# A change to a kernel

A Trainium2 kernel in Tile for eight cores. Each change is traced through the code before it is run; then its result is given, and at the end why.

## The inputs

From the reference program:

~~~python
kernel_name = 'mk_metaformer_d1_conv_nchw96_cbf418'
~~~

The reference program's inputs, by name, type and shape, before any split over the cores:

~~~text
x: bfloat16 [4, 96, 256, 256]
L0_conv_Wv: bfloat16 [96, 96]
L0_conv_bv: bfloat16 [96]
L0_conv_Wqk: bfloat16 [192, 96]
L0_conv_bqk: bfloat16 [192]
L0_conv_Wm1: bfloat16 [2, 256]
L0_conv_bm1: bfloat16 [256]
L0_conv_Wm2: bfloat16 [256, 3]
L0_conv_bm2: bfloat16 [3]
L0_conv_Wdw: bfloat16 [96, 1, 5, 5]
L0_conv_bdw: bfloat16 [96]
L0_conv_Wp: bfloat16 [96, 96]
L0_conv_bp: bfloat16 [96]
L0_ffn_W1: bfloat16 [384, 96]
L0_ffn_b1: bfloat16 [384]
L0_ffn_W2: bfloat16 [96, 384]
L0_ffn_b2: bfloat16 [96]
~~~

## The kernel

This version passes the check below.

~~~python
import numpy as np
import concourse.bass as bass
from concourse import mybir
from concourse.kernels.custom_comms.mesh import tile_mesh_allgather_device
from concourse.replica_groups import get_cc_xor_peer_info
BF = mybir.dt.bfloat16
F16 = mybir.dt.float16
F32 = mybir.dt.float32
I16 = mybir.dt.int16
I32 = mybir.dt.int32
ALU = mybir.AluOpType
ACT = mybir.ActivationFunctionType
AX = mybir.AxisListType
C = 96
HID = 384
NB = 16
T = 2048
SCALE = 32.0 ** -0.5
CHUNKS = [(s,) for s in range(16)]
EARLY = {"x", "sqa", "rb", "vc", "q", "k", "vt", "P", "am", "av", "ar", "at", "rf", "rbf", "Rb"}
BOUNDS = (float(np.exp(38.0)), float(np.exp(30.0)), 40.0)
MAGIC = 1.5 * 2.0 ** 31
def input_shard_spec():
    return {"x": (("core_a", "core_b"), None, None, None)}
def _consts():
    ident = np.eye(128, dtype=np.float32)
    d = -(np.arange(15) - 7).astype(np.float32)
    v = np.sign(d) * np.log1p(np.abs(d))
    rel = np.stack([np.repeat(v, 15), np.tile(v, 15)]).astype(np.float32)
    p = np.arange(128)
    my, mx, w2 = (p % 64) // 8, p % 8, p // 64
    n = np.arange(64)
    ny, nx = n // 8, n % 8
    same_c = ((mx[:, None] < 4) == (nx[None] < 4)) | (w2[:, None] == 0)
    same_r = (my[:, None] < 4) == (ny[None] < 4)
    sel = np.zeros((128, 16, 32), np.float32)
    for j in range(16):
        sel[p, j, 2 * j + w2] = 1.0
    flags = np.zeros((2, 128), np.float32)
    flags[1] = 1.0
    return ident, rel, same_c.astype(np.float32), (~same_r).astype(np.float32), sel, flags
def kernel(tc, ins, outs):
    nc = tc.nc
    out = outs[0]
    x = ins["x"]
    hh = nc.sync.partition_id() % 2
    hh = nc.sync.snap(hh)
    ident_c, rel_c, samec_c, diffr_c, sel_c, flags_c = _consts()
    d_ident = nc.inline_tensor(ident_c, name="c_ident")
    d_rel = nc.inline_tensor(rel_c, name="c_rel")
    d_samec = nc.inline_tensor(samec_c, name="c_samec")
    d_diffr = nc.inline_tensor(diffr_c, name="c_diffr")
    d_sel = nc.inline_tensor(sel_c.reshape(128, 512), name="c_sel")
    d_flags = nc.inline_tensor(flags_c, name="c_flags")
    from contextlib import ExitStack
    es = ExitStack()
    with es:
        cp = es.enter_context(tc.tile_pool(name="consts", bufs=1))
        pp = es.enter_context(tc.tile_pool(name="psum", bufs=1, space=bass.MemoryType.PSUM))
        dp = es.enter_context(tc.tile_pool(name="dram", bufs=1, space=bass.MemoryType.DRAM))
        def W(shape, dt, tag, bufs=1):
            return (pools.get("guarded") or (wpb if tag in EARLY else pools["late"])).tile(shape, dt, name=tag, tag=tag, bufs=bufs)
        def PS(tag=None, bufs=None, shape=(128, 512), dt=F32):
            n = int(np.prod(shape[1:]))
            v = pp.tile([128, 512 if dt == F32 else 1024], dt, name="bank", tag="bank", bufs=8)[:shape[0], :n]
            if len(shape) == 3:
                v = v.rearrange("p (a b) -> p a b", b=shape[2])
            return v
        ident = cp.tile([128, 128], BF, name="ident")
        idf16 = cp.tile([128, 128], F16, name="idf16")
        sel = cp.tile([128, 16, 32], BF, name="sel")
        flag = cp.tile([128, 1], F32, name="flag")
        nflag = cp.tile([128, 1], F32, name="nflag")
        ones = cp.tile([128, 1], BF, name="ones")
        pools = {}
        es2 = es.enter_context(ExitStack())
        wpb = es2.enter_context(tc.tile_pool(name="early", bufs=1))
        def load_rows(dst, i0, n):
            xi = x[0]
            if i0 + n <= 126:
                nc.sync.dma_start(dst, xi[:, bass.ds(hh * 128 + (2 + i0), n), :])
            elif i0 >= 126:
                nc.sync.dma_start(dst, xi[:, bass.ds(hh * (-128) + (128 + i0 - 126), n), :])
            else:
                k = 126 - i0
                load_rows(dst[:, 0:k], i0, k)
                load_rows(dst[:, k:n], 126, n - k)
        first_x = {}
        for s_ in range(2):
            first_x[s_] = W([C, T], BF, "x", 3)
            load_rows(first_x[s_][:].rearrange("c (r w) -> c r w", w=256), 2 + 8 * s_, 8)
        stage_pool = tc.tile_pool(name="stage", bufs=1)
        sp = stage_pool.__enter__()
        idst = sp.tile([128, 128], F32, name="idst")
        nc.sync.dma_start(idst[:], d_ident[:, :])
        nc.vector.tensor_copy(ident[:], idst[:])
        nc.vector.tensor_copy(idf16[:], idst[:])
        nc.vector.memset(ones[:], 1.0)
        nc.sync.dma_start(flag[:], d_flags[bass.ds(hh, 1), :].rearrange("a p -> p a"))
        nc.vector.tensor_scalar(nflag[:], flag[:], -1.0, 1.0, op0=ALU.mult, op1=ALU.add)
        gacc = cp.tile([128, NB, 6], F32, name="gacc")
        gmax = cp.tile([C, 64], F32, name="gmax")
        gval = cp.tile([128, 3], F32, name="gval")
        glim = cp.tile([128, 3], F32, name="glim")
        gbit = cp.tile([128, 3], BF, name="gbit")
        gmine = cp.tile([1, 16], F32, name="gmine")
        gall = cp.tile([1, 8, 16], F32, name="gall")
        gsum = cp.tile([1, 1], F32, name="gsum")
        gint = cp.tile([1, 1], I32, name="gint")
        nc.gpsimd.memset(gmax[:], 0.0)
        nc.gpsimd.memset(gval[:], 0.0)
        nc.gpsimd.memset(gmine[:], 0.0)
        for i, b in enumerate(BOUNDS):
            nc.gpsimd.memset(glim[:, i:i + 1], b)
        wT = {}
        for nm, key, bkey, r0 in (("q", "L0_conv_Wqk", "L0_conv_bqk", 0), ("k", "L0_conv_Wqk", "L0_conv_bqk", 96), ("v", "L0_conv_Wv", "L0_conv_bv", 0)):
            raw = sp.tile([C, C], BF, name="raw" + nm)
            nc.sync.dma_start(raw[:], ins[key][r0:r0 + C, :])
            s = sp.tile([C, 1], F32, name="rs" + nm)
            nc.vector.tensor_reduce(s[:], raw[:], AX.X, ALU.add)
            nc.vector.tensor_scalar(s[:], s[:], -1.0 / C, None, op0=ALU.mult)
            cen = sp.tile([C, C], F16, name="cen" + nm)
            nc.vector.tensor_scalar(cen[:], raw[:], s[:, 0:1], None, op0=ALU.add)
            ps = PS(shape=(C, C))
            nc.tensor.matmul(ps[:], cen[:], idf16[:C, :C], start=True, stop=True)
            w = cp.tile([128, C], F16, name="wT" + nm)
            nc.vector.memset(w[C:128, :], 0.0)
            nc.vector.tensor_copy(w[:C, :], ps[:])
            br = sp.tile([C + 1, C], BF, name="br" + nm)
            nc.sync.dma_start(br[C:C + 1, :], ins[bkey][r0:r0 + C].rearrange("(a o) -> a o", a=1))
            nc.vector.tensor_copy(w[C:C + 1, :], br[C:C + 1, :])
            wT[nm] = w
        rawp = sp.tile([C, C], BF, name="rawp")
        nc.sync.dma_start(rawp[:], ins["L0_conv_Wp"][:, :])
        ps = PS(shape=(C, C))
        nc.tensor.matmul(ps[:], rawp[:], ident[:C, :C], start=True, stop=True)
        wpT = cp.tile([128, C], BF, name="wpT")
        nc.vector.memset(wpT[C:128, :], 0.0)
        nc.vector.tensor_copy(wpT[:C, :], ps[:])
        bdw = sp.tile([C, 1], BF, name="bdw")
        nc.sync.dma_start(bdw[:], ins["L0_conv_bdw"][:].rearrange("(o a) -> o a", a=1))
        bpr = sp.tile([C, 1], BF, name="bpr")
        nc.sync.dma_start(bpr[:], ins["L0_conv_bp"][:].rearrange("(o a) -> o a", a=1))
        ps = PS(shape=(C, 1))
        nc.tensor.matmul(ps[:], wpT[:C, :], bdw[:], start=True, stop=True)
        cvec = cp.tile([C, 1], F32, name="cvec")
        nc.vector.tensor_tensor(cvec[:], ps[:], bpr[:], op=ALU.add)
        def q_mul_tile(dst_f16, src):
            nc.vector.tensor_copy(dst_f16, src)
            nc.vector.tensor_scalar(dst_f16.bitcast(I16), dst_f16.bitcast(I16), MAGIC, MAGIC, op0=ALU.add, op1=ALU.subtract)
        w1T = cp.tile([128, HID], F16, name="w1T")
        nc.vector.memset(w1T[C:128, :], 0.0)
        w2T = cp.tile([128, 3, C], F16, name="w2T")
        for i in range(3):
            r = sp.tile([128, C], BF, name="w1r%d" % i)
            nc.sync.dma_start(r[:], ins["L0_ffn_W1"][i * 128:(i + 1) * 128, :])
            rq = sp.tile([128, C], F16, name="w1q%d" % i)
            q_mul_tile(rq[:], r[:])
            ps = PS(shape=(C, 128), dt=F16)
            nc.tensor.transpose(ps[:], rq[:], idf16[:])
            nc.vector.tensor_copy(w1T[:C, i * 128:(i + 1) * 128], ps[:])
        r = sp.tile([C, HID], BF, name="w2r")
        nc.sync.dma_start(r[:], ins["L0_ffn_W2"][:, :])
        rq = sp.tile([C, HID], F16, name="w2q")
        q_mul_tile(rq[:], r[:])
        for i in range(3):
            ps = PS(shape=(128, C), dt=F16)
            nc.tensor.transpose(ps[:], rq[:, i * 128:(i + 1) * 128], idf16[:C, :C])
            nc.vector.tensor_copy(w2T[:, i, :], ps[:])
        b1 = cp.tile([128, 3], F32, name="b1")
        b2 = cp.tile([C, 1], F32, name="b2")
        b1r = sp.tile([128, 3], BF, name="b1r")
        nc.sync.dma_start(b1r[:], ins["L0_ffn_b1"][:].rearrange("(i p) -> p i", p=128))
        b1h = sp.tile([128, 4], F16, name="b1h")
        nc.vector.tensor_copy(b1h[:, 0:3], b1r[:])
        b2r = sp.tile([C, 1], BF, name="b2r")
        nc.sync.dma_start(b2r[:], ins["L0_ffn_b2"][:].rearrange("(p a) -> p a", a=1))
        nc.vector.tensor_copy(b1h[:C, 3:4], b2r[:])
        nc.vector.tensor_scalar(b1h[:, 0:3].bitcast(I16), b1h[:, 0:3].bitcast(I16), MAGIC, MAGIC, op0=ALU.add, op1=ALU.subtract)
        nc.vector.tensor_scalar(b1h[:C, 3:4].bitcast(I16), b1h[:C, 3:4].bitcast(I16), MAGIC, MAGIC, op0=ALU.add, op1=ALU.subtract)
        nc.vector.tensor_copy(b1[:], b1h[:, 0:3])
        nc.vector.tensor_copy(b2[:], b1h[:C, 3:4])
        relt = sp.tile([2, 225], F32, name="relt")
        nc.sync.dma_start(relt[:], d_rel[:, :])
        wm1r = sp.tile([2, 256], BF, name="wm1r")
        nc.sync.dma_start(wm1r[:], ins["L0_conv_Wm1"][:, :])
        wm1 = sp.tile([2, 256], F32, name="wm1")
        nc.vector.tensor_copy(wm1[:], wm1r[:])
        bm1r = sp.tile([128, 2], BF, name="bm1r")
        nc.sync.dma_start(bm1r[:], ins["L0_conv_bm1"][:].rearrange("(i p) -> p i", p=128))
        bm1 = sp.tile([128, 2], F32, name="bm1")
        nc.vector.tensor_copy(bm1[:], bm1r[:])
        wm2r = sp.tile([128, 2, 3], BF, name="wm2r")
        nc.sync.dma_start(wm2r[:], ins["L0_conv_Wm2"][:, :].rearrange("(i p) h -> p i h", p=128))
        wm2 = sp.tile([128, 2, 3], F16, name="wm2")
        nc.vector.tensor_copy(wm2[:], wm2r[:])
        bm2r = sp.tile([128, 3], BF, name="bm2r")
        nc.sync.dma_start(bm2r[:], ins["L0_conv_bm2"][:].partition_broadcast(128))
        hid = sp.tile([128, 2, 15, 15], F32, name="hid")
        for i in range(2):
            ps = PS(shape=(128, 225))
            nc.tensor.matmul(ps[:], wm1[:, i * 128:(i + 1) * 128], relt[:], start=True, stop=True)
            nc.scalar.activation(hid[:, i].rearrange("p a b -> p (a b)"), ps[:], ACT.Relu, bias=bm1[:, i:i + 1])
        h8 = sp.tile([128, 2, 2, 8, 15, 8], F16, name="h8")
        for b0 in range(8):
            nc.vector.tensor_copy(h8[:, 0, :, b0], hid[:, :, :, b0:b0 + 8])
            nc.vector.tensor_tensor(h8[:, 1, :, b0], hid[:, :, :, b0:b0 + 8], h8[:, 0, :, b0], op=ALU.subtract)
        mc = sp.tile([128, 64], F32, name="mc")
        mr_ = sp.tile([128, 64], F32, name="mr_")
        nc.sync.dma_start(mc[:], d_samec[:, :])
        nc.sync.dma_start(mr_[:], d_diffr[:, :])
        EB = cp.tile([128, 4, 3, 64], BF, name="EB")
        def bias_table():
            psb = PS(shape=(64, 64, 3))
            for n in range(64):
                ny, nx = n // 8, n % 8
                for i in range(4):
                    nc.tensor.matmul(psb[:, n, :], h8[:, i // 2, i % 2, 7 - nx, 7 - ny:15 - ny, :].rearrange("p a b -> p (a b)"), wm2[:, i % 2, :], start=(i == 0), stop=(i == 3))
            bsum = sp.tile([128, 64, 3], F32, name="bsum")
            nc.vector.tensor_tensor(bsum[:64], psb[:], bm2r[:64].unsqueeze(1).to_broadcast([64, 64, 3]), op=ALU.add)
            psb = PS(shape=(128, 64, 3))
            nc.tensor.matmul(psb[64:128].rearrange("p n h -> p (n h)"), idst[:64, :64], bsum[:64].rearrange("p n h -> p (n h)"), start=True, stop=True)
            nc.vector.tensor_copy(bsum[64:128], psb[64:128])
            bh = sp.tile([128, 3, 64], F32, name="bh")
            bt3 = sp.tile([128, 3, 64], F32, name="bt3")
            lbs = [sp.tile([128, 3, 64], F32, name="lb%d" % i) for i in range(3)]
            rowf = sp.tile([128, 64], F32, name="rowf")
            nc.vector.tensor_scalar(rowf[:], mr_[:], flag[:, 0:1], None, op0=ALU.mult)
            nc.vector.tensor_scalar(rowf[:], rowf[:], -1.0, 1.0, op0=ALU.mult, op1=ALU.add)
            nc.vector.tensor_copy(bh[:], bsum[:].rearrange("p n h -> p h n"))
            b3 = [128, 3, 64]
            nc.vector.tensor_reduce(gval[:, 2:3], bh[:].rearrange("p h n -> p (h n)"), AX.X, ALU.max)
            nc.gpsimd.dma_start(LBd[:, 0], bh[:])
            both = sp.tile([128, 64], F32, name="both")
            nc.vector.tensor_tensor(both[:], mc[:], rowf[:], op=ALU.mult)
            nc.scalar.activation(EB[:, 0].rearrange("p h n -> p (h n)"), bh[:].rearrange("p h n -> p (h n)"), ACT.Exp)
            for i, m_ in ((1, mc), (2, rowf), (3, both)):
                nc.vector.tensor_scalar(m_[:], m_[:], 100.0, -100.0, op0=ALU.mult, op1=ALU.add)
                bt3 = lbs[i - 1]
                nc.vector.tensor_tensor(bt3[:], bh[:], m_[:].unsqueeze(1).to_broadcast(b3), op=ALU.add)
                nc.gpsimd.dma_start(LBd[:, i], bt3[:])
                nc.scalar.activation(EB[:, i].rearrange("p h n -> p (h n)"), bt3[:].rearrange("p h n -> p (h n)"), ACT.Exp)
        sels = sp.tile([128, 16, 32], F32, name="sels")
        nc.sync.dma_start(sels[:].rearrange("p a b -> p (a b)"), d_sel[:, :])
        nc.vector.tensor_copy(sel[:], sels[:])
        wdr = sp.tile([C, 5, 5], BF, name="wdr")
        nc.sync.dma_start(wdr[:].rearrange("c a b -> c (a b)"), ins["L0_conv_Wdw"][:, 0, :, :].rearrange("c a b -> c (a b)"))
        Z = [dp.tile([C, 6, 20, 16, 2], BF, name="Zd%d" % i) for i in range(2)]
        def put_z(i, w):
            wi = sp.tile([C, 6, 20, 16, 2], BF, name="wi%d" % i)
            for pq in range(2):
                nc.vector.tensor_copy(wi[:, :, :, :, pq], w[:, pq:pq + 6])
            nc.sync.dma_start(Z[i][:].rearrange("c d r s q -> c (d r s q)"), wi[:].rearrange("c d r s q -> c (d r s q)"))
        wz = sp.tile([C, 7, 20, 16], BF, name="wz")
        wf = wz[:].rearrange("c d r s -> c d (r s)")
        nc.vector.memset(wz[:], 0.0)
        for dx in range(5):
            for dy in range(5):
                d = 5 - dx
                o = 16 * dy
                nc.vector.tensor_copy(wf[:, d, o:o + 15 * 17 + 1:17], wdr[:, dy, dx:dx + 1].to_broadcast([C, 16]))
        put_z(0, wz)
        CW = cp.tile([128, 3, 32, 128], BF, name="CWt")
        def load_cw(zt, r0, r1, g0=0, g1=32):
            for c_ in range(3):
                for par in range(2):
                    p0 = c_ * 40 + par
                    for t in range(3):
                        d = 3 - 2 * (t - 1) - par
                        m0 = c_ * 32
                        src = zt[:, d, r0:r1].rearrange("(g c) r s q -> c r g (s q)", c=3)[c_]
                        nc.sync.dma_start(CW[p0 + 2 * r0:p0 + 2 * r1 - 1:2, t, g0:g1, m0:m0 + 32], src[:, g0:g1])
        def late_taps():
            wl = sp.tile([C, 7, 20, 16], BF, name="wl")
            nc.vector.tensor_copy(wl[:].rearrange("c d r s -> c (d r s)"), wz[:].rearrange("c d r s -> c (d r s)"))
            for (r, s) in ((14, 10), (14, 11), (15, 11), (12, 12), (13, 12), (13, 13)):
                nc.vector.tensor_scalar(wl[:, :, r, s], wl[:, :, r, s], nflag[:C, 0:1], None, op0=ALU.mult)
            wfl = sp.tile([C, 5, 5], F32, name="wfl")
            nc.vector.tensor_scalar(wfl[:], wdr[:], flag[:C, 0:1], None, op0=ALU.mult)
            for (r, s, dy) in ((12, 10, 4), (11, 11, 4), (12, 11, 3), (15, 12, 1), (16, 12, 0), (15, 13, 0)):
                for dx in range(5):
                    d = 5 - dx
                    nc.vector.tensor_tensor(wl[:, d, r, s:s + 1], wl[:, d, r, s:s + 1], wfl[:, dy, dx:dx + 1], op=ALU.add)
            put_z(1, wl)
            stage_pool.__exit__(None, None, None)
            pools["late"] = es2.enter_context(tc.tile_pool(name="late", bufs=1, reuse_waits="tile"))
        LBd = dp.tile([128, 4, 3, 64], F32, name="LBd")
        Vd = dp.tile([C, 132, 2, 130], BF, name="Vd")
        CVd = [dp.tile([C, 16, 2, 128], BF, name="CVd%d" % u) for u in range(8)]
        r1d = [dp.tile([16, 128], F16, name="r1d%d" % s) for s in range(17)]
        r2d = [dp.tile([16, 128], F16, name="r2d%d" % s) for s in range(16)]
        Rd = [dp.tile([C, 64], BF, name="Rd%d" % s) for s in range(16)]
        every = [nc.dram_tensor("every%d" % c, [8, C, len(bs) * T], BF) for c, bs in enumerate(CHUNKS)]
        mhalf = cp.tile([128, 16], F32, name="mhalf")
        nc.vector.memset(mhalf[:], -0.5)
        xs_t = [cp.tile([128, T], F16, name="xs%d" % i) for i in range(2)]
        ao_t = [cp.tile([128, 8, 256], BF, name="ao%d" % i) for i in range(5)]
        cv_t = [cp.tile([128, 8, 2, 128], BF, name="cv%d" % i) for i in range(2)]
        xe = sp.tile([128, 1024], F16, name="xe")
        tt_t = [cp.tile([128, T], F16, name="tt%d" % i) for i in range(2)]
        ci_t = cp.tile([128, 32, 130], BF, name="ci")
        for t_ in xs_t + [xe]:
            nc.gpsimd.memset(t_[C:128, :].bitcast(F32), 0.0)
            nc.gpsimd.memset(t_[C:C + 1, :], 1.0)
        def clear_pads():
            nc.gpsimd.memset(CW[:].rearrange("p a b c -> p (a b c)").bitcast(F32), 0.0)
            nc.gpsimd.memset(ci_t[96:128].rearrange("p a b -> p (a b)").bitcast(F32), 0.0)
            for t_ in ao_t:
                nc.gpsimd.memset(t_[C:128].rearrange("p a b -> p (a b)").bitcast(F32), 0.0)
            for t_ in cv_t:
                nc.gpsimd.memset(t_[C:128].rearrange("p a b c -> p (a b c)").bitcast(F32), 0.0)
            for t_ in tt_t:
                nc.gpsimd.memset(t_[C:128, :].bitcast(F32), 0.0)
        cen = cp.tile([C, C], F16, name="cen")
        nc.vector.tensor_scalar(cen[:], idf16[:C, :C], 1.0 / C, None, op0=ALU.subtract)
        def evac(e, o, i):
            if e == "v":
                nc.vector.tensor_copy(o, i)
            else:
                nc.scalar.activation(o, i, ACT.Copy)
        class Stats:
            def __init__(self, xt, sq, nch, eps, dtile, tag):
                self.__dict__.update(xt=xt, sq=sq, nch=nch, eps=eps, dt=dtile, tag=tag)
            def mm(self):
                self.st = st = PS(shape=(128, 2, self.nch))
                for c in range(self.nch):
                    sl = slice(c * 128, (c + 1) * 128)
                    nc.tensor.matmul(st[:, 0, c:c + 1], self.xt[:, sl], ones[:C, :], start=True, stop=True)
                    nc.tensor.matmul(st[:, 1, c:c + 1], self.sq[:, sl], ones[:C, :], start=True, stop=True)
            def small(self):
                nch, tag, st = self.nch, self.tag, self.st
                m = W([128, 16], F32, tag + "m", 2)
                v = W([128, 16], F32, tag + "v", 2)
                self.rr = rr = W([128, 32], F16, tag + "r", 2)
                nc.vector.tensor_scalar(m[:, :nch], st[:, 0, :], 1.0 / C, None, op0=ALU.mult)
                nc.vector.tensor_tensor(v[:, :nch], m[:, :nch], m[:, :nch], op=ALU.mult)
                nc.vector.scalar_tensor_tensor(v[:, :nch], st[:, 1, :], 1.0 / C, v[:, :nch], op0=ALU.mult, op1=ALU.subtract)
                nc.vector.tensor_scalar(v[:, :nch], v[:, :nch], 0.0, self.eps, op0=ALU.max, op1=ALU.add)
                nc.gpsimd.tensor_tensor(rr[:, :nch], v[:, :nch], mhalf[:, :nch], op=ALU.pow)
            def fin(self):
                k = self.nch
                tp = PS(shape=(32, 128), dt=F16)
                nc.tensor.transpose(tp[:k, :], self.rr[:, :k], idf16[:])
                ts = W([32, 128], F16, self.tag + "t", 2)
                nc.vector.tensor_copy(ts[:k, :], tp[:k, :])
                nc.sync.dma_start(self.dt[0:k, :], ts[:k, :])
        def vtile():
            vc = W([C, 2216], BF, "vc", 1)
            def view(o):
                return vc[:, o:o + 2080].rearrange("c (r q i) -> c r q i", q=2, i=130)
            return vc, view
        def v_store(vc, view, n, dst_rows):
            nc.gpsimd.tensor_copy(view(0)[:, :n, :, 1:3], view(129)[:, :n, :, 0:2])
            v = view(0)
            nc.gpsimd.tensor_copy(v[:, :n, 0, 0:1], v[:, :n, 0, 2:3])
            nc.gpsimd.tensor_copy(v[:, :n, 1, 0:1], v[:, :n, 1, 1:2])
            nc.gpsimd.tensor_copy(v[:, :n, 0, 129:130], v[:, :n, 0, 128:129])
            nc.gpsimd.tensor_copy(v[:, :n, 1, 129:130], v[:, :n, 1, 127:128])
            for (i0, k0, m) in dst_rows:
                nc.gpsimd.dma_start(Vd[:, i0:i0 + m].rearrange("c r q i -> c (r q i)"), vc[:, k0 * 260:(k0 + m) * 260])
        class Ln1:
            def __init__(self, loads, nrows, dtile, xs):
                self.n = nrows * 256
                self.dt, self.xs, self.nrows = dtile, xs, nrows
                if "guarded" not in pools and loads[0][1] - 2 in (0, 8):
                    self.xt = first_x[(loads[0][1] - 2) // 8]
                    return
                self.xt = W([C, T], BF, "x", 3)
                xv = self.xt[:, :self.n].rearrange("c (r w) -> c r w", w=256)
                for (k, i0, m) in loads:
                    load_rows(xv[:, k:k + m], i0, m)
            def square(self):
                sq = W([C, T], BF, "sqa", 1)
                nc.gpsimd.tensor_tensor(sq[:, :self.n], self.xt[:, :self.n], self.xt[:, :self.n], op=ALU.mult)
                self.st = Stats(self.xt, sq, self.n // 128, 1e-6, self.dt, "a")
            def fin(self):
                self.st.fin()
                self.rb = rb = W([C, T], F16, "rb", 1) if self.nrows == 8 else sp.tile([C, 1024], F16, name="rbe")
                nch = self.n // 128
                nc.sync.dma_start(rb[:, :self.n], self.dt[0:nch, :].rearrange("a b -> (a b)").partition_broadcast(C))
            def apply(self):
                n = self.n
                x3 = self.xt[:, :n].rearrange("c (r w) -> c r w", w=256)
                r3 = self.rb[:, :n].rearrange("c (r w) -> c r w", w=256)
                o3 = self.xs[:C, :n].rearrange("c (w r x) -> c r w x", w=32, x=8)
                def win(a):
                    return a[:, :, 4:252].rearrange("c r (w x) -> c r w x", x=8)
                nc.vector.tensor_tensor(o3[:, :, 0:31, :], win(x3), win(r3), op=ALU.mult)
                nc.vector.tensor_tensor(o3[:, :, 31, 0:4], x3[:, :, 252:256], r3[:, :, 252:256], op=ALU.mult)
                nc.vector.tensor_tensor(o3[:, :, 31, 4:8], x3[:, :, 0:4], r3[:, :, 0:4], op=ALU.mult)
        class Edge(Ln1):
            def __init__(self):
                Ln1.__init__(self, ((0, 0, 2), (2, 130, 2)), 4, r1d[16], xe)
            def v(self):
                vc, view = vtile()
                for k in range(2):
                    ps = PS(shape=(C, 512))
                    nc.tensor.matmul(ps[:].rearrange("c (r w x) -> c r w x", r=2, x=8), wT["v"][:], self.xs[:, 0:1024].rearrange("c (w r x) -> c r w x", w=32, x=8)[:, 2 * k:2 * k + 2], start=True, stop=True)
                    evac("a", view(3)[:, 2 * k:2 * k + 2, :, 0:128].rearrange("c r q i -> c r i q"), ps[:].rearrange("c (r i q) -> c r i q", r=2, q=2))
                v_store(vc, view, 4, ((0, 0, 2), (130, 2, 2)))
        class Band(Ln1):
            def __init__(self, s):
                self.s = s
                self.qkt = [None, None]
                Ln1.__init__(self, ((0, 2 + 8 * s, 8),), 8, r1d[s], xs_t[s % 2])
            def qk(self, hf):
                qk = self.qkt[hf] = {}
                for nm in ("q", "k"):
                    t_ = W([C, 1024], BF, nm, 2)
                    for e in range(2):
                        ps = PS(shape=(C, 512))
                        nc.tensor.matmul(ps[:], wT[nm][:], self.xs[:, hf * 1024 + e * 512:hf * 1024 + (e + 1) * 512], start=True, stop=True)
                        evac("a", t_[:, e * 512:(e + 1) * 512], ps[:])
                        yield
                    qk[nm] = t_
            def vpoly(self):
                xw = self.xs[:].rearrange("c (w r x) -> c r w x", w=32, x=8)
                vc, view = vtile()
                for k in range(4):
                    ps = PS(shape=(C, 512))
                    nc.tensor.matmul(ps[:].rearrange("c (r w x) -> c r w x", r=2, x=8), wT["v"][:], xw[:, 2 * k:2 * k + 2], start=True, stop=True)
                    evac("a", view(3)[:, 2 * k:2 * k + 2, :, 0:128].rearrange("c r q i -> c r i q"), ps[:].rearrange("c (r i q) -> c r i q", r=2, q=2))
                    yield
                v_store(vc, view, 8, ((2 + 8 * self.s, 0, 8),))
            def vtok(self):
                self.vt = vt = W([128, 16, C], BF, "vt", 2)
                for j0 in range(0, 16, 5):
                    nj = min(5, 16 - j0)
                    ps = PS(shape=(128, 5, C))
                    for j in range(nj):
                        nc.tensor.matmul(ps[:, j, :], self.xs[:, (j0 + j) * 128:(j0 + j + 1) * 128], wT["v"][:], start=True, stop=True)
                    evac("v", vt[:, j0:j0 + nj, :], ps[:, :nj, :])
                    yield
            def scores(self, hf):
                if hf == 0:
                    self.P = W([128, 3, 16, 64], BF, "P", 2)
                P, qk = self.P, self.qkt[hf]
                sps = [PS("s", 3, shape=(128, 8, 64)) for _ in range(3)]
                for j in range(8):
                    if j == 4:
                        yield
                    for w2 in range(2):
                        c0 = (2 * j + w2) * 64
                        for h in range(3):
                            nc.tensor.matmul(sps[h][w2 * 64:(w2 + 1) * 64, j, :], qk["k"][32 * h:32 * h + 32, c0:c0 + 64],
                                             qk["q"][32 * h:32 * h + 32, c0:c0 + 64], start=True, stop=True)
                for h in range(3):
                    nc.scalar.activation(P[:, h, hf * 8:hf * 8 + 8, :], sps[h][:], ACT.Exp, scale=SCALE, accum_out=gacc[:, self.s, hf * 3 + h:hf * 3 + h + 1])
                    e0 = 2 if self.s == NB - 1 else 0
                    nj = 8 if hf == 0 else 7
                    p1 = P[:, h, hf * 8:hf * 8 + nj, :]
                    nc.vector.tensor_tensor(p1, p1, EB[:, e0, h, :].unsqueeze(1).to_broadcast([128, nj, 64]), op=ALU.mult)
                    if hf == 1:
                        p2 = P[:, h, 15, :]
                        nc.vector.tensor_tensor(p2, p2, EB[:, e0 + 1, h, :], op=ALU.mult)
                yield
            def sums(self):
                P, s = self.P, self.s
                Rp = PS("pv", 2, shape=(C, 64))
                for j in range(16):
                    for h in range(3):
                        nc.tensor.matmul(Rp[32 * h:32 * h + 32, :], sel[:, j, :], P[:, h, j, :], start=(j == 0), stop=(j == 15), tile_position=(0, 32 * h))
                rf = W([C, 64], F32, "rf", 2)
                nc.vector.reciprocal(rf[:], Rp[:])
                nc.vector.tensor_tensor(gmax[:], gmax[:], rf[:], op=ALU.max)
                rbf = W([C, 64], BF, "rbf", 2)
                nc.vector.tensor_copy(rbf[:], rf[:])
                nc.sync.dma_start(Rd[s][:, :], rbf[:])
                self.Rb = Rb = W([C, 32, 64], BF, "Rb", 2)
                nc.sync.dma_start(Rb[:].rearrange("p a b -> p (a b)"), Rd[s][:, :].rearrange("(h w) n -> h (w n)", h=3).unsqueeze(1).to_broadcast([3, 32, T]))
            def guarded_scores(self, hf):
                if hf == 0:
                    self.P = W([128, 3, 16, 64], BF, "P", 2)
                    self.Rb = W([C, 32, 64], BF, "Rb", 2)
                    nc.gpsimd.memset(self.Rb[:], 1.0)
                P, qk = self.P, self.qkt[hf]
                e0 = 2 if self.s == NB - 1 else 0
                for h in range(3):
                    ps = PS(shape=(128, 8, 64))
                    for j in range(8):
                        for w2 in range(2):
                            c0 = (2 * j + w2) * 64
                            nc.tensor.matmul(ps[w2 * 64:(w2 + 1) * 64, j, :], qk["q"][32 * h:32 * h + 32, c0:c0 + 64],
                                             qk["k"][32 * h:32 * h + 32, c0:c0 + 64], start=True, stop=True)
                    t_ = W([128, 8, 64], F32, "gt", 2)
                    for (j0, j1, e) in ((0, 8, e0),) if hf == 0 else ((0, 7, e0), (7, 8, e0 + 1)):
                        nc.vector.scalar_tensor_tensor(t_[:, j0:j1], ps[:, j0:j1], SCALE, lbt[:, e, h, :].unsqueeze(1).to_broadcast([128, j1 - j0, 64]), op0=ALU.mult, op1=ALU.add)
                    mx = W([128, 8], F32, "gm", 2)
                    nc.vector.tensor_reduce(mx[:], t_[:], AX.X, ALU.max)
                    nc.vector.tensor_tensor(t_[:], t_[:], mx[:].unsqueeze(2).to_broadcast([128, 8, 64]), op=ALU.subtract)
                    nc.scalar.activation(t_[:], t_[:], ACT.Exp)
                    sm = W([128, 8], F32, "gs", 2)
                    nc.vector.tensor_reduce(sm[:], t_[:], AX.X, ALU.add)
                    nc.vector.reciprocal(sm[:], sm[:])
                    p_ = W([128, 8, 64], BF, "gp", 2)
                    nc.vector.tensor_tensor(p_[:], t_[:], sm[:].unsqueeze(2).to_broadcast([128, 8, 64]), op=ALU.mult)
                    ps = PS(shape=(128, 8, 64))
                    for j in range(8):
                        for w2 in range(2):
                            b = slice(w2 * 64, (w2 + 1) * 64)
                            nc.tensor.matmul(ps[b, j, :], p_[b, j, :], ident[b, b], start=True, stop=True, tile_position=(w2 * 64, w2 * 64))
                    evac("a", P[:, h, hf * 8:hf * 8 + 8, :], ps[:])
            def pv(self, hf):
                P, vt, Rb = self.P, self.vt, self.Rb
                self.ao = ao_t[self.s % 5]
                ao = self.ao[:C]
                for _ in range(1):
                    u = [PS("pv", 2, shape=(C, 8, 64)) for _ in range(2)]
                    for j in range(8):
                        if j == 4:
                            yield
                        jj = hf * 8 + j
                        for w2 in range(2):
                            for h in range(3):
                                nc.tensor.matmul(u[w2][32 * h:32 * h + 32, j, :], vt[w2 * 64:(w2 + 1) * 64, jj, 32 * h:32 * h + 32],
                                                 P[w2 * 64:(w2 + 1) * 64, h, jj, :], start=True, stop=True, tile_position=(w2 * 64, 32 * h))
                    yield
                    for w2 in range(2):
                        x0 = hf * 128 + w2 * 8 + 4
                        nj = 7 if (hf == 1 and w2 == 1) else 8
                        rb = Rb[:].rearrange("c (a t) n -> c a t n", t=2)[:, hf * 8:hf * 8 + 8, w2, :]
                        uu = u[w2][:]
                        uv = uu.rearrange("c j (r x) -> c j r x", x=8)
                        rv = rb.rearrange("c j (r x) -> c j r x", x=8)
                        ap0 = ao[:, :, x0:x0 + 8]
                        oap = bass.AP(ap0.tensor, ap0.offset, [list(ap0.ap[0]), [16, nj], list(ap0.ap[1]), list(ap0.ap[2])])
                        nc.vector.tensor_tensor(oap, uv[:, 0:nj], rv[:, 0:nj], op=ALU.mult)
                        if nj == 7:
                            u7 = uu[:, 7, :].rearrange("c (r x) -> c r x", x=8)
                            r7 = rb[:, 7, :].rearrange("c (r x) -> c r x", x=8)
                            nc.vector.tensor_tensor(ao[:, :, 252:256], u7[:, :, 0:4], r7[:, :, 0:4], op=ALU.mult)
                            nc.vector.tensor_tensor(ao[:, :, 0:4], u7[:, :, 4:8], r7[:, :, 4:8], op=ALU.mult)
            def proj_load(self):
                s = self.s
                self.cv = cv_t[self.s % 2]
                cv = self.cv[:C]
                u, r0 = s // 2, (s % 2) * 8
                nc.sync.dma_start(cv.rearrange("c r q i -> c (r q i)"), CVd[u][:, r0:r0 + 8].rearrange("c r q i -> c (r q i)"))
            def res_load(self):
                s = self.s
                self.xr = xr = W([C, T], BF, "xr", 2)
                load_rows(xr[:].rearrange("c (r w) -> c r w", w=256), 2 + 8 * s, 8)
            def proj(self):
                ao, cv, xr = self.ao, self.cv, self.xr
                self.x1 = x1 = W([C, T], F16, "x1", 4)
                for k in range(4):
                    ps = PS(shape=(C, 512))
                    nc.tensor.matmul(ps[:], wpT[:], ao[:, 2 * k:2 * k + 2, :].rearrange("c r w -> c (r w)"), start=True, stop=False)
                    nc.tensor.matmul(ps[:].rearrange("c (r i q) -> c r i q", r=2, q=2), wpT[:], cv[:, 2 * k:2 * k + 2].rearrange("c r q i -> c r i q"), start=False, stop=True)
                    sl = slice(k * 512, (k + 1) * 512)
                    nc.vector.scalar_tensor_tensor(x1[:, sl], ps[:], cvec[:, 0:1], xr[:, sl], op0=ALU.add, op1=ALU.add)
                    yield
                sq = W([C, T], BF, "sqb", 2)
                nc.gpsimd.tensor_tensor(sq[:], x1[:], x1[:], op=ALU.mult)
                self.st2 = Stats(x1, sq, 16, 1e-5, r2d[self.s], "b")
            def fin2(self):
                self.st2.fin()
                self.rm = rm = W([C, T], F16, "rm", 2)
                nc.sync.dma_start(rm[:], r2d[self.s][:, :].rearrange("a b -> (a b)").partition_broadcast(C))
            def ln2(self):
                x1, rm = self.x1, self.rm
                self.tt = tt_t[self.s % 2]
                tt = self.tt[:C]
                for k in range(4):
                    sl = slice(k * 512, (k + 1) * 512)
                    ps = PS(shape=(C, 512))
                    nc.tensor.matmul(ps[:], cen[:], x1[:, sl], start=True, stop=True)
                    nc.vector.tensor_tensor(tt[:, sl], ps[:], rm[:, sl], op=ALU.mult)
                    yield
                nc.vector.tensor_scalar(tt.bitcast(I16), tt.bitcast(I16), MAGIC, MAGIC, op0=ALU.add, op1=ALU.subtract)
                self.y = [None, None]
            def ffn1(self, k):
                self.y[k] = y = W([128, 3, 1024], F16, "y", 2)
                for i in range(3):
                    for e in range(2):
                        sl = slice(k * 1024 + e * 512, k * 1024 + (e + 1) * 512)
                        ps = PS(shape=(128, 512))
                        nc.tensor.matmul(ps[:], w1T[:, i * 128:(i + 1) * 128], self.tt[:, sl], start=True, stop=True)
                        evac("a", y[:, i, e * 512:(e + 1) * 512], ps[:])
                        yield
                    nc.vector.tensor_scalar(y[:, i], y[:, i], b1[:, i:i + 1], 0.0, op0=ALU.add, op1=ALU.max)
                    nc.vector.tensor_scalar(y[:, i].bitcast(I16), y[:, i].bitcast(I16), MAGIC, MAGIC, op0=ALU.add, op1=ALU.subtract)
            def ffn2(self, k):
                if k == 0:
                    self.z = W([C, T], F16, "z", 1)
                y, z, x1 = self.y[k], self.z, self.x1
                for e in range(2):
                    ps = PS(shape=(C, 512))
                    for i in range(3):
                        nc.tensor.matmul(ps[:], w2T[:, i, :], y[:, i, e * 512:(e + 1) * 512], start=(i == 0), stop=(i == 2))
                    evac("a", z[:, k * 1024 + e * 512:k * 1024 + (e + 1) * 512], ps[:])
                    yield
                if k == 1:
                    nc.vector.tensor_scalar(z[:], z[:], b2[:, 0:1], None, op0=ALU.add)
                    ob = x1[:].bitcast(BF)
                    nc.gpsimd.tensor_tensor(ob, x1[:], z[:], op=ALU.add)
                    if "guarded" in pools:
                        nc.sync.dma_start(again[:, self.s * T:(self.s + 1) * T], ob)
                    else:
                        nc.gpsimd.dma_start(out[0, :, 4 + 8 * self.s:12 + 8 * self.s, :].rearrange("c r w -> c (r w)"), ob)
        cvs = {}
        def conv_load(u):
            for c_ in range(3):
                src = Vd[:, 16 * u:16 * u + 20].rearrange("(g c) r q i -> c (r q) g i", c=3)[c_]
                nc.sync.dma_start(ci_t[c_ * 40:c_ * 40 + 40, :, :], src)
        def conv(u, g0, g1):
            if g0 == 0:
                cvs[u] = W([C, 32, 128], BF, "co", 1)
            co = cvs[u]
            for g4 in range(g0, g1):
                ps = PS(shape=(128, 4, 128))
                for gg in range(4):
                    g = g4 * 4 + gg
                    for t in range(3):
                        nc.tensor.matmul(ps[:, gg, :], CW[:, t, g, :], ci_t[:, g, t:t + 128], start=(t == 0), stop=(t == 2))
                    if gg == 1:
                        yield
                evac("a", co[:, g4 * 4:g4 * 4 + 4, :], ps[:C])
                yield
            if g1 == 8:
                for c_ in range(3):
                    dst = CVd[u][:].rearrange("(g c) r q i -> c (r q) g i", c=3)[c_]
                    nc.sync.dma_start(dst, co[c_ * 32:c_ * 32 + 32, :, :])
        bands = {}
        def B(s):
            return bands.get(s)
        def run(*gens):
            gens = [g for g in gens if g is not None]
            while gens:
                for g in list(gens):
                    try:
                        next(g)
                    except StopIteration:
                        gens.remove(g)
        def proj_step(p):
            return 16 if p in (12, 13) else 17 if p > 13 else p + 4
        def ffn_step(p):
            return proj_step(p) + 1
        def conv_parts(t):
            if t == 16:
                return [(7, 0, 8)]
            u, odd = (t - 2) // 2, t % 2
            return [(u, 4 * odd, 4 * odd + 4)] if 0 <= u < 7 else []
        def step(t):
            b0, b1_, b2_ = B(t), B(t + 1), B(t + 2)
            bps = [bands[p] for p in range(NB) if proj_step(p) == t]
            bfs = [bands[p] for p in range(NB) if ffn_step(p) == t]
            more, bfs = bfs[1:], bfs[:1]
            nbs = [bands[p] for p in range(NB) if proj_step(p) == t + 1]
            pieces = [(u, g, g + 1) for (u, g0, g1) in conv_parts(t) for g in range(g0, g1)]
            per = len(pieces) // 4
            def cv(k):
                return seq(*[conv(*a) for a in pieces[per * k:per * (k + 1)]])
            def seq(*gens):
                for g in gens:
                    if g is not None:
                        yield from g
            def of(b, f, *a):
                return getattr(b, f)(*a) if b else None
            def each(bs, f, *a):
                return seq(*[getattr(b, f)(*a) for b in bs])
            if 0 <= t + 3 < NB and not B(t + 3):
                bands[t + 3] = Band(t + 3)
            if b2_:
                b2_.st.mm()
                b2_.st.small()
            run(of(b1_, "qk", 0), cv(0))
            hook(t, 0)
            run(of(b1_, "vpoly"), each(bps, "proj"))
            for b in nbs:
                b.res_load()
            if b2_:
                b2_.fin()
            run(of(b1_, "scores", 0), each(bfs, "ln2"))
            hook(t, 1)
            run(of(b1_, "qk", 1), of(b1_, "vtok"), cv(1))
            run(each(bfs, "ffn1", 0), seq(cv(2), cv(3)))
            if t % 2 and 0 <= t - 1 <= 14:
                conv_load((t - 1) // 2)
            if t in (14, 15):
                load_cw(Z[1], 11, 17, 16 * (t % 2), 16 * (t % 2) + 16)
            for b in bps:
                b.st2.mm()
            hook(t, 2)
            run(of(b1_, "scores", 1), of(b0, "pv", 0))
            for b in bps:
                b.st2.small()
            run(each(bfs, "ffn1", 1), of(b0, "pv", 1))
            if b2_:
                b2_.apply()
            if B(t + 3):
                B(t + 3).square()
            hook(t, 3)
            run(each(bfs, "ffn2", 0))
            for b in nbs:
                b.proj_load()
            if b1_:
                b1_.sums()
            run(each(bfs, "ffn2", 1))
            for b in more:
                run(b.ln2())
                run(b.ffn1(0))
                run(b.ffn1(1))
                run(b.ffn2(0))
                run(b.ffn2(1))
            for b in bps:
                b.fin2()
        def store(c, r):
            n, r0 = len(CHUNKS[c]) * 8, 132 * (r % 2) + 4 * (1 - r % 2) + 8 * CHUNKS[c][0]
            m = min(n, 256 - r0)
            for (a, k0, k1) in ((r0, 0, m), (0, m, n)):
                if k1 > k0:
                    nc.gpsimd.dma_start(out[r // 2, :, a:a + k1 - k0, :].rearrange("c r w -> c (r w)"), every[c][r][:, k0 * 256:k1 * 256])
        entered = []
        def comm(sends, recvs, piece):
            if not sends and not recvs:
                return
            for arm in tc.SwitchCoreId([mybir.EngineType.Pool], n=128):
                r = arm.logical % 8
                if r == 0:
                    if not entered:
                        cc.wait_entry_barrier(synchronizes=[every[0][:, :, :]])
                    for c in recvs:
                        if piece == 0:
                            cc.wait_inc(cc.sems[c], 80, acquire=[every[c][:, :, :]])
                        for r_ in range(2 * piece, 2 * piece + 2):
                            if r_:
                                store(c, r_)
                for c in sends:
                    if r:
                        p = get_cc_xor_peer_info(arm.logical, r)
                        cc.remote_dma(every[c][r], bands[c].x1[:].bitcast(BF), remote_sem=cc.sems[c], pid=p.peer_pid,
                                      routing_id=p.peer_routing_id, dma_engine_mask=p.peer_dma_mask)
            entered.append(1)
        def hook(t, piece):
            sends = [p for p in range(NB) if ffn_step(p) + 1 == t] if piece == 0 else []
            recvs = [p for p in range(NB) if ffn_step(p) + 2 == t]
            comm(sends, recvs, piece)
        def flag_send():
            nc.vector.tensor_reduce(gval[:, 0:1], gacc[:].rearrange("p a b -> p (a b)"), AX.X, ALU.max)
            nc.vector.tensor_reduce(gval[:C, 1:2], gmax[:], AX.X, ALU.max)
            nc.vector.tensor_tensor(gbit[:], gval[:], glim[:], op=ALU.is_gt)
            ps = PS(shape=(1, 3))
            nc.tensor.matmul(ps[:], ones[:], gbit[:], start=True, stop=True)
            nc.vector.tensor_copy(gmine[:, 0:3], ps[:])
            cc.remote_dma_broadcast_einops(gall[:], gmine[:], remote_sem=cc.sems[16], repeat="R p f -> S p R f")
        def flag_read():
            cc.wait_inc(cc.sems[16], 16, acquire=[gall[:]])
            nc.vector.tensor_reduce(gsum[:], gall[:].rearrange("p a b -> p (a b)"), AX.X, ALU.add)
            nc.vector.tensor_copy(gint[:], gsum[:])
            return nc.values_load(gint[:, :], min_val=0, max_val=128 * 3 * 8, skip_runtime_bounds_check_because="a count of at most 128 * 3 * 8 flags")
        with tc.collective(replica_groups=[list(range(8))], sems=len(CHUNKS) + 1, shared_outs=[e[:, :, :] for e in every] + [gall[:]]) as cc:
            with tc.manual_schedule(engines={mybir.EngineType.PE, mybir.EngineType.Activation, mybir.EngineType.DVE, mybir.EngineType.Pool, mybir.EngineType.SP}):
                for t in range(-3, NB + 3):
                    step(t)
                    if t == 15:
                        flag_send()
                    if t == -3:
                        bands[1] = Band(1)
                    if t == -2:
                        bias_table()
                        ed = Edge()
                        clear_pads()
                        load_cw(Z[0], 0, 20)
                        ed.square()
                    if t == -1:
                        ed.st.mm()
                        ed.st.small()
                        ed.fin()
                    if t == 0:
                        ed.apply()
                        ed.v()
                        late_taps()
                unsafe = flag_read()
                for t in (NB + 3, NB + 4):
                    for k in range(4):
                        hook(t, k)
        es2.close()
        again = dp.tile([C, NB * T], BF, name="again")
        again_all = dp.tile([8, C, NB * T], BF, name="again_all")
        with tc.If(unsafe != 0):
            with tc.tile_pool(name="guarded", bufs=1) as gpool:
                pools["guarded"] = gpool
                lbt = gpool.tile([128, 4, 3, 64], F32, name="lbt")
                for w2 in range(2):
                    for i in range(4):
                        for h in range(3):
                            nc.sync.dma_start(lbt[w2 * 64:(w2 + 1) * 64, i, h, :], LBd[w2 * 64:(w2 + 1) * 64, i, h, :].rearrange("m n -> n m"))
                for s_ in range(NB):
                    b = Band(s_)
                    b.square()
                    b.st.mm()
                    b.st.small()
                    b.fin()
                    b.apply()
                    run(b.vtok())
                    for hf in range(2):
                        run(b.qk(hf))
                        b.guarded_scores(hf)
                        run(b.pv(hf))
                    b.proj_load()
                    b.res_load()
                    run(b.proj())
                    b.st2.mm()
                    b.st2.small()
                    b.fin2()
                    run(b.ln2())
                    for k in range(2):
                        run(b.ffn1(k))
                        run(b.ffn2(k))
                tile_mesh_allgather_device(tc, again_all[:], again[:], replica_groups=[list(range(8))])
                for r in range(8):
                    r0 = 4 + 128 * (r % 2)
                    m = min(128, 256 - r0)
                    for (a, k0, k1) in ((r0, 0, m), (0, m, 128)):
                        if k1 > k0:
                            nc.sync.dma_start(out[r // 2, :, a:a + k1 - k0, :].rearrange("c r w -> c (r w)"), again_all[r][:, k0 * 256:k1 * 256])
~~~

## The check

Each version is built for the chip and then run in the instruction-level simulator with its race detector on. The run must end, and the outputs must be finite and agree with the reference within bounds. A version can fail by a data race, a semaphore race, a deadlock, NaN or inf, wrong values, a read of memory that it has not written, or a refusal by the build. The simulator fills memory that was never written with NaN and refuses most reads of bytes that still belong to an earlier tile. Tile gives a tile its slot at its first write; tiles of one tag take their slots in the order in which the code first writes them, while other ready work may be reordered; a deadlock over slots is found when the kernel is built.

## Change 1, to the kernel above

~~~diff
--- before.py
+++ after.py
@@ -633,12 +633,12 @@
                     except StopIteration:
                         gens.remove(g)
         def proj_step(p):
-            return 16 if p in (12, 13) else 17 if p > 13 else p + 4
+            return 15 if p == 12 else 16 if p > 12 else p + 4
         def ffn_step(p):
-            return proj_step(p) + 1
+            return 17 if p > 12 else proj_step(p) + 1
         def conv_parts(t):
-            if t == 16:
-                return [(7, 0, 8)]
+            if t >= 14:
+                return [(t - 8, 0, 8)] if t < 16 else []
             u, odd = (t - 2) // 2, t % 2
             return [(u, 4 * odd, 4 * odd + 4)] if 0 <= u < 7 else []
         def step(t):
@@ -646,7 +646,7 @@
             bps = [bands[p] for p in range(NB) if proj_step(p) == t]
             bfs = [bands[p] for p in range(NB) if ffn_step(p) == t]
             more, bfs = bfs[1:], bfs[:1]
-            nbs = [bands[p] for p in range(NB) if proj_step(p) == t + 1]
+            nbs = [bands[p] for p in range(NB - 1) if proj_step(p) == t + 1]
             pieces = [(u, g, g + 1) for (u, g0, g1) in conv_parts(t) for g in range(g0, g1)]
             per = len(pieces) // 4
             def cv(k):
@@ -675,10 +675,11 @@
             hook(t, 1)
             run(of(b1_, "qk", 1), of(b1_, "vtok"), cv(1))
             run(each(bfs, "ffn1", 0), seq(cv(2), cv(3)))
-            if t % 2 and 0 <= t - 1 <= 14:
+            if t % 2 and 0 <= t - 1 <= 13:
                 conv_load((t - 1) // 2)
-            if t in (14, 15):
-                load_cw(Z[1], 11, 17, 16 * (t % 2), 16 * (t % 2) + 16)
+            if t == 14:
+                conv_load(7)
+                load_cw(Z[1], 11, 17)
             for b in bps:
                 b.st2.mm()
             hook(t, 2)
@@ -705,6 +706,53 @@
                 run(b.ffn2(1))
             for b in bps:
                 b.fin2()
+        def last_steps():
+            b11, b12, b13, b14, b15 = [bands[p] for p in range(11, 16)]
+            def stats(b):
+                b.st2.mm()
+                b.st2.small()
+            def parts(c, *ks):
+                for k in ks:
+                    comm([], [c], k)
+            comm([10], [], 0)
+            run(b11.ln2(), b13.proj())
+            b15.res_load()
+            b15.proj_load()
+            run(b11.ffn1(0), b14.proj())
+            parts(9, 0, 1)
+            stats(b13)
+            run(b11.ffn1(1))
+            b13.fin2()
+            stats(b14)
+            run(b11.ffn2(0), b12.ln2())
+            b14.fin2()
+            parts(9, 2, 3)
+            run(b11.ffn2(1), b12.ffn1(0))
+            comm([11], [], 0)
+            run(b12.ffn1(1), b13.ln2())
+            parts(10, 0, 1)
+            run(b12.ffn2(0), b13.ffn1(0), b15.proj())
+            stats(b15)
+            run(b12.ffn2(1))
+            b15.fin2()
+            comm([12], [], 0)
+            parts(10, 2, 3)
+            run(b13.ffn1(1), b14.ln2())
+            parts(11, 0, 1)
+            run(b13.ffn2(0), b14.ffn1(0))
+            run(b13.ffn2(1))
+            comm([13], [], 0)
+            parts(11, 2, 3)
+            run(b14.ffn1(1), b15.ln2())
+            parts(12, 0, 1)
+            run(b14.ffn2(0), b15.ffn1(0))
+            run(b14.ffn2(1))
+            comm([14], [], 0)
+            parts(12, 2, 3)
+            run(b15.ffn1(1))
+            run(b15.ffn2(0))
+            run(b15.ffn2(1))
+            comm([15], [], 0)
         def store(c, r):
             n, r0 = len(CHUNKS[c]) * 8, 132 * (r % 2) + 4 * (1 - r % 2) + 8 * CHUNKS[c][0]
             m = min(n, 256 - r0)
@@ -751,7 +799,7 @@
             return nc.values_load(gint[:, :], min_val=0, max_val=128 * 3 * 8, skip_runtime_bounds_check_because="a count of at most 128 * 3 * 8 flags")
         with tc.collective(replica_groups=[list(range(8))], sems=len(CHUNKS) + 1, shared_outs=[e[:, :, :] for e in every] + [gall[:]]) as cc:
             with tc.manual_schedule(engines={mybir.EngineType.PE, mybir.EngineType.Activation, mybir.EngineType.DVE, mybir.EngineType.Pool, mybir.EngineType.SP}):
-                for t in range(-3, NB + 3):
+                for t in range(-3, NB):
                     step(t)
                     if t == 15:
                         flag_send()
@@ -771,10 +819,11 @@
                         ed.apply()
                         ed.v()
                         late_taps()
+                last_steps()
                 unsafe = flag_read()
-                for t in (NB + 3, NB + 4):
+                for c in (13, 14, 15):
                     for k in range(4):
-                        hook(t, k)
+                        comm([], [c], k)
         es2.close()
         again = dp.tile([C, NB * T], BF, name="again")
         again_all = dp.tile([8, C, NB * T], BF, name="again_all")
~~~

### Trace

1. The hunks in order.
 - `proj_step`, `ffn_step`: bands 12 to 15 move; `conv_parts` runs whole conv 6 at t=14 and whole conv 7 at t=15 (`ci_t`, tag `co`, `CVd[6]`, `CVd[7]`).
 - `nbs` uses `range(NB - 1)`: band 15's `xr` and `cv_t` loads leave `step`.
 - `conv_load` for odd t stops at t=13; t=14 loads `ci_t` for u=7 and all 32 groups of `CW` rows 11..16.
 - `last_steps` replaces steps 16 to 18: tags `x1`(4), `xr`(2), `sqb`(2), `br`(2), `rm`(2), `y`(2), `z`(1), `tt_t`, `cv_t`, `cc.sems[9..12]`.
 - The step loop ends at t=15; receives 13, 14, 15 follow `flag_read`.

2. Coverage of bands. For p=0..11, proj is at p+4; 12 is at 15; 13, 14, 15 fall at 16, which never runs. `step(15)` has bps = [11, 12] and bfs = [10]. `last_steps` then runs proj 13, 14, 15 and ln2/ffn 11 to 15. Each band is projected once and passes through the FFN once.

3. Coverage of sends and receives. Hooks up to t=15 send p with `ffn_step(p)+1 <= 15`, so 0..9, and receive `ffn_step(p)+2 <= 15`, so 0..8. `last_steps` sends 10..15 and receives 9..12; the tail receives 13..15. Each receive runs pieces 0 to 3, and `wait_inc(cc.sems[c], 80...)` occurs once per semaphore, at piece 0. Each semaphore gets the same seven peer sends as before. The entry barrier belongs to the first `comm`, still at t=6 (`ffn_step(0)` is 5).
 Could core 0 wait for ever? Peers skip the receive arm, so their sends never depend on core 0's stores.

4. Conv 6 at t=14. Pieces number 8, `per` is 2, and `cv(0)`..`cv(3)` all run before `conv_load(7)`. `conv_load(6)` ran at t=13. `g0 == 0` allocates `co` at piece 0 and `g1 == 8` stores `CVd[6]` at piece 7. `ci_t` and `CW` are overwritten only after every matmul of conv 6 is written, so tracked WAR waits order them.

5. Conv 7 at t=15. `conv_load(7)` reads `Vd` rows 112..131. Band 15 writes rows 122..129 in `vpoly` at t=14, before the load in the same step; rows 130 and 131 come from the edge at t=0. `load_cw(Z[1], 11, 17)` uses the defaults 0 and 32, giving the full-width slice that `load_cw(Z[0], 0, 20)` uses, on six rows. `Z[1]` was stored at t=0. `CVd[7]` is stored at the end of `cv(3)` in step 15.

6. Loads for 11 and 12 at t=14. `xr` has two slots: `xr`(12) takes the slot of `xr`(10), read by `b10.proj` earlier in this step. `proj_load` of 12 writes `cv_t[0]`, last read by `b10.proj`, and reads `CVd[6]`, stored in `cv(3)` before it.
 At t=15, 13 and 14 load `xr` after proj 11 and 12; their `cv_t` loads follow `CVd[7]`. Band 15 loads in `last_steps` after `b13.proj` has run out, so both `xr`(13) and `cv_t[1]` are free.

7. `ao_t`. pv of band 15 at t=15 writes `ao_t[0]`; its old reader `b10.proj` was at t=14. Bands 11 to 15 use indices 1, 2, 3, 4, 0, so no index repeats before the delayed projections.

8. `x1`, four slots. `x1`(13) needs `x1`(9), sent at `hook(15, 0)`. `x1`(14) needs `x1`(10), sent by `comm([10], [], 0)` before it. `x1`(15) needs `x1`(11), sent by `comm([11], [], 0)` two runs earlier. All readers precede the new first write.

9. `sqb`, `br`, `rm`. `sqb`(13) and (14) need (11) and (12), consumed by `st2.mm` at t=15; `sqb`(15) needs (13), consumed by `stats(b13)`. `br`(13) needs (11), whose `fin2` ended step 15; (14) needs (12) likewise; (15) needs (13), finished by `b13.fin2()`. `rm`(13) needs (11), read by the first run; `rm`(14) needs (12), read by `b12.ln2()` in the run just before `b14.fin2()`; `rm`(15) needs (13), read before `b15.fin2()`.

10. `tt_t`. `b12.ln2` writes index 0, free since band 10; `b13.ln2` writes index 1 after both `ffn1` of 11; `b14.ln2` follows both of 12; `b15.ln2` follows both of 13. `ln2` always runs out before that band's `ffn1`, so `self.y` is set.

11. `y`, two slots. `run(b11.ffn2(1), b12.ffn1(0))` is clean: `y`(12,0) takes `y`(11,0), finished by `ffn2(0)`. But `run(b12.ffn2(0), b13.ffn1(0), b15.proj())` starts with `y`(12,0) and `y`(12,1) both live. After the first yield of `ffn2(0)`, `b13.ffn1(0)` writes `y`(13,0), while `ffn2(0)` has its e=1 matmuls still to come. Is that a slot deadlock?
 Queue by queue: PE holds e=0 matmuls, the ffn1 matmul, two proj matmuls, then the e=1 matmuls. Activation holds the z copy, then the `y`(13,0) copy waiting for the e=1 matmuls. Those read `y`(12,0), already complete, and a fresh bank: z, ffn1, proj and e=1 take four of eight, earlier banks being emptied by instructions ahead of the waiting copy. DVE's first proj add needs only its proj bank, `cvec` and `xr`(15). Nothing PE must do before e=1 needs the waiting copy, so the wait is met; per-engine order has no cycle.
 The builder would have to pin a global order across engines to stall here; the printed lines name a set of engines, and the exact rule of `manual_schedule` is not printed.

12. The same pattern returns in `run(b13.ffn2(0), b14.ffn1(0))` and `run(b14.ffn2(0), b15.ffn1(0))`, with fewer generators, and resolves the same way. `y`(13,1) and `y`(14,1) follow `ffn2(1)` of the preceding band. `z` has one slot, but each new `z` follows the previous band's Pool add in `ffn2(1)`.

13. PSUM. In step 15 the two `st` banks wait through `pv(0)`, which takes two more: four of eight. In `last_steps`, `stats` evacuates its bank at once. Accumulation groups stay in their own banks, and each opens with `start=True`; the Trainium skill says a first matmul with `first_mm` clears the bits of its bank and quadrants, and no new groups share a bank.

14. Flags. `flag_send` still follows step 15; `scores` and `sums` of band 15 ran at t=14, so `gacc` and `gmax` are complete. No tile tag or size is new, so space is unchanged.

15. Weighing. The riskiest access is the first write of `y`(13,0) while `y`(12,0) still has readers; it closes because those readers are PE matmuls that need nothing behind the waiting Activation copy. All other slots are freed in program order. The forecast is a pass, with a slot deadlock at build as the remaining doubt.

Verdict before the run: it passes the check (chance of passing: 77 in 100).

### Result

The version passed the check.

## Why change 1 passed

A near version deadlocked:

~~~text
concourse.bass_interp.DeadlockException: Deadlock detected!
Tile xr_12062 (needed by I-12063, InstDMACopy from kernel.py::81) is waiting for a slot of tag 'xr' (without tag= or offset=, a tile's tag is its name) of pool 'late' (bufs=2); all of that tag's slots are held by xr_12058, xr_12060.
If the tiles on a line above must be live at the same time, raise bufs= for their tag or give some of them another tag.
Core 0, ins I-12064, InstDMACopy from kernel.py::83 deadlocked waiting for instruction I-12063, InstDMACopy from kernel.py::81 to start in instruction I-12064
[cut]
~~~

From that version to this one:

~~~diff
--- before.py
+++ after.py
@@ -647,5 +647,5 @@
             bfs = [bands[p] for p in range(NB) if ffn_step(p) == t]
             more, bfs = bfs[1:], bfs[:1]
-            nbs = [bands[p] for p in range(NB) if proj_step(p) == t + 1]
+            nbs = [bands[p] for p in range(NB - 1) if proj_step(p) == t + 1]
             pieces = [(u, g, g + 1) for (u, g0, g1) in conv_parts(t) for g in range(g0, g1)]
             per = len(pieces) // 4
~~~

The easiest place to break was the pair of `xr` slots, `W([C, T], BF, "xr", 2)`. The first hunk puts the projections of bands 13, 14 and 15 all at step 16. At t=15, `proj_step(p) == t + 1` over `range(NB)` therefore selects three bands, and `for b in nbs: b.res_load()` takes three `xr` tiles in a row. `range(NB - 1)` leaves 13 and 14. Band 15 loads in `last_steps`, after `run(b11.ln2(), b13.proj())` has written the last read of `xr`(13).

The near version differs only in that line. Its message has one `xr` tile waiting while two others hold both slots. The bands are inferred: likely `xr_12062` is band 15, because only its rows (122, 8) cross 126, so `load_rows` splits them over two branches, matching I-12063 and I-12064.

The wait could never end. `b13.proj` frees the slot, but it reads `cv`, which `proj_load` fetches with `nc.sync.dma_start` behind the blocked load. The rule, from the message and the code: under `manual_schedule`, which fixes the order of each engine it names, the slot that a load waits for must be freed by work that does not need anything queued behind that load. The kernel before the change never selected more than two bands per step.

On a chip. No chip run of this version is shown, and a pass in the simulator leaves that open.

The trace in hindsight. Step 6 decided it: "Band 15 loads in `last_steps` after `b13.proj` has run out, so both `xr`(13) and `cv_t[1]` are free".

Step 1 is false where it gives "`cc.sems[9..12]`" for `last_steps`: receives use 9 to 12, but `comm` sends 10 to 15 there, so semaphores 9 to 15 are touched. Its "bands 12 to 15 move" is false for band 13, which keeps `proj_step` 16 and `ffn_step` 17.

Step 11 is false in "needs only its proj bank, `cvec` and `xr`(15)". That add also first writes `x1`(15), whose slot `x1`(11) holds until its send and store are done; step 8 covers it.

Step 13 is false in "Accumulation groups stay in their own banks": the groups of `conv` and of `Stats.mm` share a bank, but each ends before the next opens.

Step 15 is false in "All other slots are freed in program order": `y`(14,0) and `y`(15,0) wait in the same way, as step 12 says.

Step 11 left the exact rule of `manual_schedule` open. The pass settles that the waiting `y`(13,0) write, and those of step 12, do not deadlock. The named riskiest access was `y`, not the `xr` line.

To carry over. When a schedule change moves several projections to one step, count the tiles that step's prefetch takes from a tag against its `bufs`, and check whether the reader that frees a slot needs a DMA queued behind the blocked load.
